# A change to a kernel

A Trainium2 kernel in raw Bass. Each change is traced through the code before it is run; then its result is given, and at the end why.

## The inputs

The reference program's inputs, by name, type and shape:

~~~text
x: float32 [4, 512, 512]
ctx_1024: float32 [4, 512, 256]
L0_attn_w_atten: float32 [1536, 512]
L0_attn_w_proj: float32 [512, 512]
L0_xattn_Wq: float32 [128, 256]
L0_xattn_bq: float32 [128]
L0_xattn_Wk: float32 [128, 256]
L0_xattn_bk: float32 [128]
L0_ffn_W_router: float32 [512, 8]
L0_ffn_We_gate: float32 [8, 512, 352]
L0_ffn_We_up: float32 [8, 512, 352]
L0_ffn_We_down: float32 [8, 352, 512]
L0_ffn_Ws_gate: float32 [512, 704]
L0_ffn_Ws_up: float32 [512, 704]
L0_ffn_Ws_down: float32 [704, 512]
~~~

## The kernel

This version passes the check below. Parts that the changes do not touch are left out, as marked.

~~~python
from contextlib import ExitStack
import numpy as np
import concourse.bass as bass
from concourse import mybir
P = 128
F32 = mybir.dt.float32
F32R = mybir.dt.float32r
I32 = mybir.dt.int32
ALU = mybir.AluOpType
ACT = mybir.ActivationFunctionType
AX_X = mybir.AxisListType.X
BATCHES, TOKENS, DIM = 4, 512, 512
CTX = 256
HEADS, HDIM = 16, 32
EXPERTS, EDIM = 8, 352
SHARED = 2
SLOTS = EXPERTS + SHARED
TT = TOKENS // P
TILES = BATCHES * TT
CC = DIM // P
GROUPS = HEADS * HDIM // P
GH = P // HDIM
STEPS = GROUPS * TT
ALL_STEPS = BATCHES * STEPS
ALL_GROUPS = BATCHES * GROUPS
LEAST = 2
ROUTED_TILES = 2 * TILES + 2 * (EXPERTS - 2)
SLOT_COLS = ROUTED_TILES + 2
GU_SIZE, D_SIZE = SLOTS * 2 * DIM * EDIM, SLOTS * EDIM * DIM
EXP_LAG, INVERT_LAG, TURN_LAG, WEIGH_LAG = 1, 2, 3, 4
WEIGH_HEAD = 1
HCHUNKS = [(f * P, min(P, EDIM - f * P)) for f in range((EDIM + P - 1) // P)]
NF = len(HCHUNKS)
EPS = 1e-5
SCALE = float(HDIM) ** -0.5
MASKED = -1e30
LOWEST = -3e38
PLACES = STEPS * GH
FFN_PLACE = BATCHES * PLACES + 4
QUERIES, KEYS = (-1, -1, 1, 1), (3, 5, 7, 7)
ROPE_RAW, ROPE_SUM = (1, 7), (8, 9)
FIRST_QUERIES, FIRST_KEYS = (45, 45, 46, 47), (50, 51, 51, 52)
# ... lines 43 to 54 stand in the diff
    context=(2, 7), context_copy=(7, 9),
    energy=(10, 11, 14, 15), energy_max=(10, 11, 14, 15), energy_exp=(11, 14, 15, 21), energy_divide=(13, 18, 21, 25),
    attention_turn=(32, 34, 34, 35), attention_copy=(33, 34, 35, 35),
    second_stats=(23, 31, 31, 32), second_variance=(33,), second_scale=(36, 36, 37, 38), second_turn=(37, 38, 39, 39),
    second_copy=(38, 38, 39, 39),
    mix=((41, 42, 43, 43), (45, 46, 49, 49), (47, 47, 53, 55), (55, 55, 57, 57)), add_mixed=(44, 49, 55, 57),
    third_stats=(45, 51, 55, 58), third_variance=(59,), third_scale=(60, 60, 60, 63), third_turn=(61, 61, 62, 65),
    third_copy=(61, 62, 63, 64), store=(63,), store_turned=(67,), router=(67, 67, 69, 70), route=(71, 72, 87))
LAST_CROSS = dict(
    CROSS, energy_exp=(11, 14, 15, 16), energy_divide=(13, 18, 19, 20),
    project=((16, 16, 17, 17), (18, 18, 19, 19), (20, 20, 21, 21), (22, 22, 23, 23)), add_projected=(18, 20, 22, 24),
    second_stats=(19, 21, 23, 25), second_variance=(26,), attention_turn=(25, 26, 27, 27), attention_copy=(25, 26, 27, 28),
    second_scale=(28, 28, 29, 29), second_turn=(30, 30, 31, 31), second_copy=(30, 31, 31, 32),
    mix=((33, 33, 34, 34), (35, 35, 36, 36), (37, 37, 38, 38), (39, 39, 40, 40)), add_mixed=(35, 37, 39, 41),
    third_stats=(36, 38, 40, 42), third_variance=(43,), third_scale=(45, 45, 46, 46), third_turn=(47, 47, 48, 48),
    third_copy=(47, 48, 48, 49), router=(50, 50, 51, 51), route=(52, 53, 54))
def build(nc, x, ctxT, waT, wpT, wqT, wkT, bq, bk, wr, we, cosT, sinT, out):
    with ExitStack() as stack:
        def sb(name, shape, dt=F32):
            return stack.enter_context(nc.sbuf_tensor(name, shape, dt))
        def sem(name):
            return stack.enter_context(nc.semaphore(name))
        acc = sb("acc", [P, TILES, DIM])
        ident = sb("ident", [P, P])
        onehot = sb("onehot", [P, 2, TILES, EXPERTS])
        weight = sb("weight", [P, 2, TILES])
        slot_i = sb("slot_i", [P, 2, TILES], I32)
        first_i = sb("first_i", [P, EXPERTS + 1], I32)
        xn3_d = nc.dram_tensor("xn3_d", [BATCHES * TOKENS, DIM], F32).ap()
        xT_d = nc.dram_tensor("xT_d", [TILES, P, CC, P], F32).ap()
        y_d = nc.dram_tensor("y_d", [ROUTED_TILES * P, DIM], F32).ap()
        attention = stack.enter_context(ExitStack())
        def sb(name, shape, dt=F32):
            return attention.enter_context(nc.sbuf_tensor(name, shape, dt))
        cos_sb = sb("cos_sb", [P, TOKENS])
        sin_sb = sb("sin_sb", [P, TOKENS])
        xnT = sb("xnT", [P, CC, TOKENS])
        rope_a = [sb(f"rope_a{i}", [P, TOKENS]) for i in range(2)]
        rope_b = [sb(f"rope_b{i}", [P, TOKENS]) for i in range(2)]
        assert (2 + CC + 4) * TOKENS >= 2 * CC * EDIM + NF * DIM
        def stack_slot(slot):
            return [sb(f"{name}{slot}", [3 * HDIM, GH, TOKENS], F32R) for name in ("qs", "ks")]
        def group_weights(g):
            return sb(f"wqk{g}", [P, CC, 2 * P])
        stacks = [stack_slot(0), None]
        wv_sb = sb("wv_sb", [P, CC, DIM])
        wqk = [None] * GROUPS
        wqk[3], wqk[2] = group_weights(3), group_weights(2)
        v_sb = sb("v_sb", [P, TT, DIM])
        assert WEIGH_LAG == TT
        probs = [sb(f"probs{i}", [P, GH, (i + 1) * P]) for i in range(2)]
        mask = sb("mask", [P, TOKENS])
        wqk[1], wqk[0] = group_weights(1), group_weights(0)
        stacks[1] = stack_slot(1)
        probs += [sb(f"probs{i}", [P, GH, (i + 1) * P]) for i in range(2, TT)]
        probsT = [sb(f"probsT{i}", [P, GH, (TT - 1 + i) * P]) for i in range(2)]
        mx = sb("mx", [P, 2, GH])
        nb = sb("nb", [P, 2, GH])
        sums = sb("sums", [P, 2, GH])
        rsum = sb("rsum", [P, 2, GH])
        inverse = sb("inverse", [P, 2, P])
        inverseT = sb("inverseT", [P, 2, TOKENS])
        ctx_sb = sb("ctx_sb", [P, CTX // P, TOKENS])
        wp_sb = sb("wp_sb", [P, CC, DIM])
        wq_sb = sb("wq_sb", [P, CTX // P, P])
        wk_sb = sb("wk_sb", [P, CTX // P, P])
        wr_sb = sb("wr_sb", [P, CC, EXPERTS])
        bias_sb = sb("bias_sb", [P, 2])
        iota8 = sb("iota8", [P, TT, EXPERTS])
        power = sb("power", [P, TT])
        class Norm:
            def __init__(self, name):
                self.stats = sb(name + "_stats", [P, TT, 6])
                self.mv = sb(name + "_mv", [P, TT, 2])
                self.veps = sb(name + "_veps", [P, TT])
                self.rstd = sb(name + "_rstd", [P, TT])
                self.stats_made = sem(name + "_stats_made")
                self.var_made = sem(name + "_var_made")
                self.root_made = sem(name + "_root_made")
                self.scaled = sem(name + "_scaled")
# ... lines 135 to 207 left out
        before = sb("before", [P, TILES + 1, EXPERTS])
# ... lines 209 to 229 left out
        def qk_places(G):
            if G <= GROUPS:
                return EARLY_QUERIES[G], EARLY_KEYS[G]
            return (QUERIES, KEYS) if G % GROUPS else (FIRST_QUERIES, FIRST_KEYS)
        def unit(G, i, half=0):
            return 2 * G + i + 2 if G else 2 * half + i
        def value_places(b):
            return (FIRST_VALUES, FIRST_VALUE_COPIES) if b == 0 else (VALUES, VALUE_COPIES)
# ... lines 238 to 283 left out
        v_done = sem("v_done")
        qk_mm = sem("qk_mm")
        rope_raw = sem("rope_raw")
# ... lines 287 to 369 left out
        def _(sp):
            def stack_high(G, i, half=0, cols=slice(0, TOKENS), done=stacked):
                sp.wait_ge(rope_high, unit(G, i, half) + 1)
# ... lines 373 to 375 left out
            def stack_low(G, i, half=0, cols=slice(0, TOKENS), done=stacked):
                j = (2, 1)[i]
                sp.wait_ge(rope_done, unit(G, i, half) + 1)
# ... lines 379 to 432 left out
            for place in range(FFN_PLACE):
                for G, i in units_at(place, EARLY_SUM, FIRST_ROPE_SUM, ROPE_SUM):
                    stack_high(G, i)
                    stack_low(G, i)
                if place == group_start(1) + EARLY_SUM[1][1]:
                    load_x(1)
                if place == group_start(2) + EARLY_SUM[2][1]:
# ... lines 440 to 446 left out
                if place == group_start(3) + EARLY_SUM[3][1]:
# ... lines 448 to 508 left out
        def _(pool):
# ... lines 510 to 528 left out
            def times_sine(G, i, half=0, cols=slice(0, TOKENS)):
                low = rope_a[i][:, cols]
                pool.wait_ge(rope_raw, 2 * unit(G, i, half) + 1)
                nc.gpsimd.tensor_tensor(low, low, sin_sb[:, cols], ALU.mult).then_inc(rope_sine, 1)
            def low_of_sum(G, i, half=0, cols=slice(0, TOKENS)):
                low, high = rope_a[i][:, cols], rope_b[i][:, cols]
                pool.wait_ge(rope_high, unit(G, i, half) + 1)
# ... lines 536 to 550 left out
            for place in range(FFN_PLACE):
                for G, i in units_at(place, EARLY_RAW, FIRST_ROPE_RAW, ROPE_RAW):
                    times_sine(G, i)
                for G, i in units_at(place, EARLY_SUM, FIRST_ROPE_SUM, ROPE_SUM):
# ... lines 555 to 604 left out
        def _(act):
# ... lines 606 to 631 left out
            def copy_values(b, t, bank):
                act.wait_ge(v_mm, b * TT + t + 1)
                nc.scalar.copy(value_tile(b, t), ps[:, bank, :].rearrange("p (g n) -> p g n", g=GROUPS)).then_inc(v_done, 1)
# ... lines 635 to 726 left out
                    silu(shared, j)
                    if j == TILES - 1:
                        turn(routed, 0)
                if j >= 1 and step == 0:
                    hidden_high(shared, j - 1)
                if place - NEXT_SPLIT in range(WC):
                    if place == NEXT_SPLIT:
                        act.wait_ge(raw_loaded, 2 * RAW)
                    high_part(1, 1, place - NEXT_SPLIT)
            hidden_high(shared, TILES - 1)
            act.wait_ge(slots_ready, 2)
            for e in range(EXPERTS):
                lo, hi = block_range(act, e)
                if e == 0:
                    lo = 0
                silu(routed, lo)
                turn(routed, lo + 1)
                if e:
                    put_routed(lo - 1)
                hidden_high(routed, lo)
                if e == 0:
                    act.wait_ge(shared.y_mm, TILES)
                split(e + 2, e % 2)
                with act.Fori(lo + 1, hi) as j:
                    silu(routed, j)
                    turn(routed, j + 1)
                    put_routed(j - 1)
                    hidden_high(routed, j)
            for j in range(TILES, 2 * TILES):
                if j + 1 < 2 * TILES:
                    turn(shared, j + 1)
                silu(shared, j)
                if j == TILES:
                    total = act.value_load(first_i[0:1, EXPERTS:EXPERTS + 1], min_val=EXPERTS * LEAST, max_val=ROUTED_TILES)
                    put_routed(total - 1)
                hidden_high(shared, j)
        @block.tensor
        def _(pe):
            pe.wait_ge(consts, 3)
            def turn_tile(norm, k, t, bank):
                pe.wait_ge(norm.scaled, k * TT + t + 1)
                for c in range(CC):
                    last = nc.tensor.transpose(ps[:, bank, c * P:(c + 1) * P], xn[:, t, c * P:(c + 1) * P], ident[:])
                last.then_inc(norm.turned, 1)
            def turn_first(b, t):
                if t == 0:
                    pe.wait_ge(rope_raw, 2 * unit(GROUPS * b - 1, 1) + 2)
                    bank = QK_BANK
                elif t == 1:
                    if b >= 2:
                        pe.wait_ge(norm2.copied, (b - 2) * TT + TT)
                    bank = X_BANK + 1
                elif t == 2:
                    pe.wait_ge(norm1.copied, b * TT + 1)
                    bank = QK_BANK
                else:
                    pe.wait_ge(norm1.copied, b * TT + 2)
                    bank = X_BANK + 1
                turn_tile(norm1, b, t, bank)
            def turn_second(p, t):
                if t < 2:
                    pe.wait_ge(aT_done, p * TT + t + 3)
                else:
                    pe.wait_ge(norm2.copied, p * TT + t - 1)
                turn_tile(norm2, p, t, X_BANK + t % 2)
            def turn_third(p, t):
                if t < 2:
                    pe.wait_ge(xm_added, p * TT + t + 3)
                else:
                    pe.wait_ge(norm3.copied, p * TT + t - 1)
                turn_tile(norm3, p, t, X_BANK + t % 2)
            def project_qk(G, i, chunks, bank, cols=slice(0, TOKENS)):
                b, g = divmod(G, GROUPS)
                if 0 in chunks and G:
                    if i:
                        before = (G - 1, 1) if bank == X_BANK else (0, 1) if bank == O_BANK else (G, 0)
                        pe.wait_ge(rope_raw, 2 * unit(*before) + 2)
                    elif g == 0:
                        pe.wait_ge(norm1.copied, b * TT + TT)
                    elif G == 1:
# ... lines 807 to 812 stand in the diff
                if CC - 1 in chunks:
                    last.then_inc(qk_mm, 1)
            def values(b, t, chunks, bank=QK_BANK):
                if 0 in chunks:
                    if b == 0:
                        before = (unit(0, 0, 1), unit(0, 1, 1), unit(1, 0), unit(1, 1))[t]
                        pe.wait_ge(rope_raw, 2 * before + 2)
                    elif t == 0:
                        pe.wait_ge(rope_raw, 2 * unit(GROUPS * b, 1) + 2)
                    elif t == 1:
                        pe.wait_ge(rope_raw, 2 * unit(GROUPS * b + 1, 1) + 2)
                    elif t == 2:
                        pe.wait_ge(v_done, b * TT + 2)
                    else:
                        pe.wait_ge(rope_raw, 2 * unit(GROUPS * b + 2, 1) + 2)
                for c in chunks:
                    v = nc.tensor.matmul(ps[:, bank, :], xnT[:, c, t * P:(t + 1) * P],
                                         wv_sb[:, c, :], start=(c == 0), stop=(c == CC - 1))
                if CC - 1 in chunks:
                    v.then_inc(v_mm, 1)
            def scores(n, h):
                G, i = divmod(n, TT)
                w = max((i + 1) * P, 2 * P)
                if n == 0 and h == 0:
                    pe.wait_ge(stacked_first, STACK)
                if h == 0 and (i == 0 and G or n == 2):
                    pe.wait_ge(stacked, (G + 1) * STACK)
                if n or h >= 2:
                    pe.wait_ge(s_masked, GH * n + h - 1)
                nc.tensor.matmul(ps[:, S_BANK + h % 2, 0:w], stacks[G % 2][0][:, h, i * P:(i + 1) * P],
                                 stacks[G % 2][1][:, h, 0:w],
# ... lines 844 to 849 stand in the diff
                    pe.wait_ge(inverse_done, n + (n % TT < TT - 1))
                for j in range(n % TT + 1):
                    last = nc.tensor.transpose(ps[:, T_BANK + h % 2, j * P:(j + 1) * P],
                                               probs[n % TT][:, h, j * P:(j + 1) * P], ident[:])
                last.then_inc(pT_mm, 1)
            def turn_inverse(n, turned):
                pe.wait_ge(inverted, n + 1)
                if turned:
                    pe.wait_ge(pT_done, GH * turned - 1 + (turned == ALL_STEPS))
                nc.tensor.transpose(ps[:, T_BANK, INVERSE_COLS[n % TT]], inverse[:, n % 2, :], ident[:])\
                    .then_inc(inverse_mm, 1)
            def weigh(n):
                G, i = divmod(n, TT)
                b, g = divmod(G, GROUPS)
                pe.wait_ge(pT_done, GH * n + GH)
                if i == 0 and G >= 1:
                    pe.wait_ge(yT_done, G)
                if g == 0:
                    pe.wait_ge(v_done, b * TT + i + 1)
                for j in range(i + 1):
                    v = value_tile(b, j)
                    for h in range(GH):
                        last = nc.tensor.matmul(ps[h * HDIM:(h + 1) * HDIM, O_BANK, i * P:(i + 1) * P],
                                                v[:, g, h * HDIM:(h + 1) * HDIM],
                                                probsT[n % 2][:, h, j * P:(j + 1) * P],
                                                start=(j == 0), stop=(j == i), skip_group_check=True)
                last.then_inc(pv_mm, 1)
            def project_out(p, t, g):
                if g == 0:
                    if t < 2:
                        pe.wait_ge(e_exp, p * TT + t + 3)
                    else:
                        pe.wait_ge(proj_added, p * TT + t - 1)
                    if p == 0 and t == 0:
                        pe.wait_ge(w_loaded, 16 * W_LOADS)
                pe.wait_ge(yT_done, p * GROUPS + g + 1)
                out_mm = nc.tensor.matmul(ps[:, X_BANK + t % 2, :], yT[:, g, t * P:(t + 1) * P], wp_sb[:, g, :],
                                          start=(g == 0), stop=(g == GROUPS - 1))
                if g == 0:
                    out_mm.then_inc(proj_first, 1)
                if g == GROUPS - 1:
                    out_mm.then_inc(proj_mm, 1)
            def project_context(p, i):
                if i == 0:
                    if p == 0:
                        pe.wait_ge(w_loaded, 16 * W_LOADS)
                        pe.wait_ge(norm1.copied, 2 * TT)
                    else:
                        pe.wait_ge(norm3.copied, p * TT)
                    pe.wait_ge(ctx_loaded, p * 16 + 16)
                elif p:
                    pe.wait_ge(r_shift, p)
                w = (wq_sb, wk_sb)[i]
                for c in range(NCTX):
                    last = nc.tensor.matmul(ps[:, X_BANK + 1 - i, :], w[:, c, :], ctx_sb[:, c, :],
                                            start=(c == 0), stop=(c == NCTX - 1))
                last.then_inc(qk2_mm, 1)
            def energies(p, t):
                if t < 2:
                    pe.wait_ge(qk2_done, 2 * p + 2)
                else:
                    pe.wait_ge(e_exp, p * TT + t - 1)
                nc.tensor.matmul(ps[:, X_BANK + t % 2, :], ctx_sb[:, 0, t * P:(t + 1) * P], ctx_sb[:, 1, :],
                                 start=True, stop=True).then_inc(e_mm, 1)
            def turn_attention(p, t):
                pe.wait_ge(a_ready, p * TT + t + 1)
                if t < 2:
                    pe.wait_ge(proj_added, p * TT + t + 3)
                else:
                    pe.wait_ge(aT_done, p * TT + t - 1)
                for c in range(TT):
                    last = nc.tensor.transpose(ps[:, X_BANK + t % 2, c * P:(c + 1) * P],
                                               xn[:, t, c * P:(c + 1) * P], ident[:])
                last.then_inc(aT_mm, 1)
            def mix(p, t, chunks):
                if 0 in chunks:
                    if t == 0:
                        pe.wait_ge(aT_done, p * TT + TT)
                        pe.wait_ge(norm2.copied, p * TT + 3)
                    elif t == 1:
# ... lines 930 to 1111 left out
        def _(dve):
# ... lines 1113 to 1129 left out
            def rope_products(G, i, bank, half=0, cols=slice(0, TOKENS)):
# ... lines 1131 to 1134 left out
                dve.wait_ge(qk_mm, unit(G, i, half) + 1)
                pass_wait(dve)
                nc.vector.stream_shuffle(low, raw, swap).then_inc(rope_raw, 1)
                nc.vector.tensor_tensor(high, raw, cos_sb[:, cols], ALU.mult).then_inc(rope_raw, 1)
            def rope_add(G, i, half=0, cols=slice(0, TOKENS)):
                low, high = rope_a[i][:, cols], rope_b[i][:, cols]
                dve.wait_ge(rope_sine, unit(G, i, half) + 1)
                dve.wait_ge(rope_raw, 2 * unit(G, i, half) + 2)
                nc.vector.tensor_tensor(low, low, high, ALU.add).then_inc(rope_sum, 1)
                dve.wait_ge(rope_sum, unit(G, i, half) + 1)
# ... lines 1145 to 1295 left out
            def attend(place):
# ... lines 1297 to 1302 left out
                for G, i in units_at(place, EARLY_RAW, FIRST_ROPE_RAW, ROPE_RAW):
                    rope_products(G, i, qk_bank(G, i))
                for G, i in units_at(place, EARLY_SUM, FIRST_ROPE_SUM, ROPE_SUM):
# ... lines 1306 to 1537 left out
~~~

## The check

Each version is built for the chip and then run in the instruction-level simulator with its race detector on. The run must end, and the outputs must be finite and agree with the reference within bounds. A version can fail by a data race, a semaphore race, a deadlock, NaN or inf, wrong values, a read of memory that it has not written, or a refusal by the build. The simulator fills memory that was never written with NaN and refuses most reads of bytes that still belong to an earlier tile.

## Change 1, to the kernel above

~~~diff
--- before.py
+++ after.py
@@ -43,12 +43,12 @@
 FIRST_ROPE_RAW, FIRST_ROPE_SUM = (47, 53), (51, 55)
 VALUES = ((-5, -5, -3, -3), (8, 9, 10, 10), (11, 12, 12, 14), (24, 24, 25, 26))
 VALUE_COPIES = (-3, 10, 14, 26)
-EARLY_QUERIES = {1: (2, 2, 3, 3), 2: (-2, -2, -1, -1), 3: (-2, -2, -1, -1), 4: (45, 45, 46, 46)}
-EARLY_KEYS = {1: (4, 4, 5, 5), 2: (0, 0, 1, 1), 3: (0, 0, 1, 1), 4: (47, 47, 48, 48)}
-EARLY_RAW = {1: (4, 6), 2: (0, 2), 3: (0, 2), 4: (47, 49)}
-EARLY_SUM = {1: (6, 8), 2: (2, 4), 3: (2, 4), 4: (49, 51)}
-FIRST_VALUES = ((-1, -1, -1, -1), (0, 0, 1, 1), (7, 7, 8, 8), (10, 10, 11, 11))
-FIRST_VALUE_COPIES = (-1, 1, 9, 12)
+EARLY_QUERIES = {1: (1, 1, 1, 4), 2: (-2, -2, -1, 0), 3: (-11, -9, -6, -2), 4: (46, 47, 47, 48)}
+EARLY_KEYS = {1: (3, 7, 7, 7), 2: (0, 2, 3, 3), 3: (-1, 1, 3, 3), 4: (48, 49, 51, 51)}
+EARLY_RAW = {1: (5, 8), 2: (0, 5), 3: (0, 7), 4: (49, 55)}
+EARLY_SUM = {1: (7, 10), 2: (3, 8), 3: (3, 9), 4: (51, 57)}
+FIRST_VALUES = ((-1, -1, -1, -1), (5, 7, 7, 9), (9, 10, 10, 10), (10, 10, 12, 13))
+FIRST_VALUE_COPIES = (-1, 10, 11, 14)
 LN1 = dict(stats=(22, 25, 27, 29), variance=(34,), scale=(37, 37, 40, 40), turn=(41, 41, 42, 42), copy=(41, 41, 43, 43))
 CROSS = dict(
     project=((17, 18, 19, 19), (23, 24, 25, 26), (22, 23, 25, 30), (30, 31, 31, 32)), add_projected=(20, 26, 31, 32),
@@ -807,6 +807,8 @@
                         pe.wait_ge(rope_raw, 2 * unit(0, 0) + 2)
                     else:
                         pe.wait_ge(v_done, b * TT + (1, 3, 4)[g - 1])
+                        if b == 0:
+                            pe.wait_ge(rope_raw, 2 * unit(G - 1, 0) + 2)
                 for c in chunks:
                     last = nc.tensor.matmul(ps[:, bank, cols], wqk[g][:, c, i * P:(i + 1) * P], xnT[:, c, cols],
                                             start=(c == 0), stop=(c == CC - 1))
@@ -844,6 +846,8 @@
                                  start=True, stop=True).then_inc(s_mm, 1)
             def turn_probs(n, h):
                 pe.wait_ge(exp_done, GH * n + h + 1)
+                if n == 0 and h < 2:
+                    pe.wait_ge(v_done, h + 1)
                 if n or h >= 2:
                     pe.wait_ge(pT_done, GH * n + h - 1)
                 if h == 2:
~~~

### Trace

1. Hunks in order.
- Tables: `EARLY_QUERIES`, `EARLY_KEYS`, `EARLY_RAW` and `EARLY_SUM` move the q/k projections, shuffles/products and sums of groups 1 to 4. `FIRST_VALUES` and `FIRST_VALUE_COPIES` move batch 0's value matmuls and their ACT copies. These touch PSUM banks, rope_a/rope_b, stacks, and `qk_mm`, `rope_raw`, `v_mm`, `v_done`.
- `project_qk`: for b == 0 with G of 2 or 3, i == 0, PE also waits `rope_raw >= 2 * unit(G - 1, 0) + 2`.
- `turn_probs`: for step 0, h 0 and 1, PE also waits `v_done >= h + 1`.
- No shape, index or allocation changes, so there is no space question.

2. Place numbers. `PLACES = STEPS * GH` = 64 a batch, 16 a group. `group_start` is not printed. The tables fit starts 0, 16, 32 for G = 1, 2, 3 and 0 for G = 4, since each group must be stacked before its scores at 16, 32, 48, 64. On that reading the places are:
- G1: queries 1,1,1,4; keys 3,7,7,7; raw 5,8; sums 7,10.
- G2: queries 14,14,15,16; keys 16,18,19,19; raw 16,21; sums 19,24.
- G3: queries 21,23,26,30; keys 31,33,35,35; raw 32,39; sums 35,41.
- G4: queries 46 to 48; keys 48 to 51; raw 49,55; sums 51,57.

3. Do counted semaphores still follow unit order? `qk_mm` is incremented on the last chunk, at 4, 7, 16, 19, 30, 35, 48, 51. That is monotone, so `dve.wait_ge(qk_mm, unit(G, i, half) + 1)` still names its own unit. Raw places 5,8,16,21,32,39,49,55 and sum places 7,10,19,24,35,41,51,57 are monotone too. `v_mm` ends at -1, 9, 10, 13 and the copies are listed at -1, 10, 11, 14. Each consumer comes no earlier than its producer.

4. G1's keys chunk 0 (place 3) now precedes queries chunk 3 (place 4). Can this hang or mix accumulations? `before` is `(G - 1, 1) if bank == X_BANK else (0, 1) if bank == O_BANK else (G, 0)`. With the last case, PE would wait at place 3 for a raw of (1,0) that needs its own place 4, a hang. The `O_BANK` case names unit (0,1), which makes sense only for G = 1. There the wait is `rope_raw >= 2*unit(0,1)+2` = 4, long met. `qk_bank` is not printed, but this branch points to a bank separate from the queries' bank. A separate bank also keeps `has_written` apart: the Trainium skill's PSUM page limits a first matmul's clearing to its own bank and quadrants.

5. G2 and G3 interleave less: chunk 3 of queries and chunk 0 of keys meet at 16 for G2, and 30 precedes 31 for G3. For G3 and G4, keys open one place before the table's raw. If keys shared the query bank, PE at 31 or 48 would wait on DVE's next place. The `X_BANK` case, waiting on (G-1,1), is what serves these groups while batch 0 has no cross attention there. For (3,1) it needs `2*unit(2,1)+2` = 16, made at DVE place 21. For (4,1) it needs 20, made at 39. Both are met earlier.

6. G3's queries now open at 21 instead of 30. What orders that write after DVE's read of (2,0)? `v_done >= 4` says nothing of it. The added line asks `2*unit(2,0)+2` = 14, which covers both products of (2,0), made at place 16. For G2 it asks 10, already implied by values t = 2. Both increments come earlier, so the new line cannot stall for ever.

7. Value banks. The `values` waits for b == 0 are `rope_raw` 6, 8, 10, 12. They follow (0,0,half 1), (0,1,half 1), (1,0), (1,1). Starts at -1, 5, 9, 10 against raws 5 and 8 for the last two are satisfied without a cycle: DVE place 8 needs `qk_mm` from PE place 7.

8. Value tile 1's copy moves from place 1 to 10. Formerly `exp_done` for (0,1), on ACT near place 5, came after it in the strict FIFO that the skill's PSUM page gives ScalarE. Now the exp precedes the copy, so `exp_done` no longer covers `T_BANK + 1`. The hunk's `pe.wait_ge(v_done, h + 1)` supplies 2 before h = 1, and 1 before h = 0. PE issues values t = 1 by place 9 and, by `TURN_LAG` = 3, the turn near 12 or 13. ACT's copy at 10 therefore has its input, and the wait cannot deadlock. Later h = 2, 3 follow on PE in program order and also wait `pT_done`.

9. `turn_inverse(0, ...)` also writes `T_BANK`. It needs step 0's sums, made on ACT after the first value copy, so the unchanged copy still precedes it.

10. Value tile 3 is copied at 14 rather than 12. If it lies in `O_BANK`, is `weigh(0)`, near place 17, ordered after it? `weigh` waits `pT_done >= 4` and `v_done >= 1`; the second does not cover it. The engine that copies the turned probabilities is in the left-out lines. If it is ACT, the fourth copy, around 15 or 16, follows place 14 on the same queue. The printed lines neither prove nor refute this; it is the weakest point. Any later `v_done >= 4` wait sits at G3, place 21.

11. xnT reuse: G3's keys now finish at 35, raw at 39. `turn_first(1, 0)` waits `rope_raw >= 2*unit(3,1)+2` = 20, then copies follow `turned`, so batch 1's xnT cannot overwrite what (3,1) reads. G4's queries at 46 wait `norm1.copied >= 8`, with copies at 41 to 43.

12. G4's last raw moves to 55, sum to 57. Values of batch 1 wait `2*unit(4,1)+2` and open near 59. Scores of step 16 at 64 wait `stacked >= 5 * STACK`. That also orders `project_context` on X_BANK, which comes after it on PE, behind raw (4,1). Stack slot 0 for G4 opens at 51, after G2's scores end at 47; slot 1 for G3 opens at 35, after G1's end at 31.

13. `load_x(1)` follows `EARLY_SUM[1][1]`, moving from 8 to 10, ahead of batch 1's stats at 22. SP waits there only on sums that arrive from DVE and Pool.

14. Weighing: no fault follows from the printed lines. The riskiest new access is the transpose into `T_BANK + 1` after a value copy that was moved past the exp; `pe.wait_ge(v_done, h + 1)` closes it. The G3 bank reuse is closed by the added `rope_raw` wait. The remaining doubt is tile 3 against `weigh(0)`, a possible race. The forecast is a pass.

Verdict before the run: it passes the check (chance of passing: 73 in 100).

### Result

The version passed the check. It also gave the right result on a Trainium2 chip.

## Why change 1 passed

A near version failed with a data race:

~~~text
RaceCondition: Single-core race (core 0)
WRITE(xnT) without proper synchronization with prior op READ(xnT) which is PE instruction #284, but this WRITE is only synchronized with PE instructions through #283.
Prior Instruction I-3405 :  PE Matmult wait:S[rope_raw]>=20 out=[dt.float32@ps_set+3072:[[4096, 128], [1, 512]]] in=[dt.float32@xnT_set:[[2048, 128], [1, 512]], dt.float32@wqk0_set+128:[[1024, 128], [1, 128]]] start_tensor_calc=True stop_tensor_calc=False tile_size=(128, 128) tile_position=(0, 0) 
[cut]
~~~

From that version to this one:

~~~diff
--- before.py
+++ after.py
@@ -45,5 +45,5 @@
 VALUE_COPIES = (-3, 10, 14, 26)
 EARLY_QUERIES = {1: (1, 1, 1, 4), 2: (-2, -2, -1, 0), 3: (-11, -9, -6, -2), 4: (46, 47, 47, 48)}
-EARLY_KEYS = {1: (3, 7, 7, 7), 2: (0, 2, 3, 3), 3: (-1, 1, 3, 3), 4: (43, 43, 51, 51)}
+EARLY_KEYS = {1: (3, 7, 7, 7), 2: (0, 2, 3, 3), 3: (-1, 1, 3, 3), 4: (48, 49, 51, 51)}
 EARLY_RAW = {1: (5, 8), 2: (0, 5), 3: (0, 7), 4: (49, 55)}
 EARLY_SUM = {1: (7, 10), 2: (3, 8), 3: (3, 9), 4: (51, 57)}
~~~

The near version breaks at G = 4, the first group to read batch 1's xnT. In `project_qk` only the i == 0 side waits for the whole of xnT: `elif g == 0: pe.wait_ge(norm1.copied, b * TT + TT)`, that is 8 here. The keys, i == 1, wait only on `rope_raw`; with `before = (G - 1, 1)` that is 2 * 9 + 2 = 20. Keys are therefore covered by following the queries' chunk 0 on PE; the Trainium skill says matmuls start in program order. Here queries open at 46 and keys at 48, so the wait for 8 comes first. The code before the change had 45 and 47, with the same protection.

The near version put keys chunks 0 and 1 at 43, ahead of queries at 46. Batch 1's turns are placed at 41, 41, 42, 42 and its copies at 41, 41, 43, 43. The message names a read of xnT with `wqk0_set+128`, `wait:S[rope_raw]>=20`, start and not stop: chunk 0 of (4,1). The xnT write reached PE only through #283, likely the last transpose; the writer, likely a norm1 copy, is cut off. The rule comes from the code and the message: a reader of all tokens must follow a wait that covers all four copies.

The trace in hindsight. The forecast was right. Step 11 came nearest: "G4's queries at 46 wait `norm1.copied >= 8`". It did not say that the keys have no such wait and are covered because 48 follows 46, and step 14 named another access as riskiest.

Step 10 is false in "Any later `v_done >= 4` wait sits at G3, place 21": `weigh(3)` waits 0 * 4 + 3 + 1 = 4 too.

Steps 2, 4, 5, 8, 9 and 10 rested on unprinted places or banks. The message shows the wait of 20 for (4,1), and the race fits start 0 for G4. The result found no race between value tile 3's copy and `weigh(0)`, but the line that orders them is not printed.

To carry over. When a schedule table moves matmul chunks, check whether a unit without its own wait for a shared input is covered only by a sibling's wait earlier on the same queue, and compare the two units' first places.
